# A change to a kernel

A Trainium2 kernel in Tile for eight cores. Each change is traced through the code before it is run; then its result is given, and at the end why.

## The inputs

From the reference program:

~~~python
kernel_name = 'mk_sandwich_d1_jaxref_r8_1482c4'
_drawn_inputs = setup_float32
def setup_float32(seed: int=0):
    np.random.seed(seed)
    _w = jnp.asarray
    def _L0_attn_setup():
        import jax, jax.numpy as jnp
        import numpy as np
        B, N, E = (2, 256, 256)
        H, D = (16, 128)
        BASE = 10000.0
        def rope(t, offset=0):
            d = t.shape[-1]
            pos = jnp.arange(t.shape[1], dtype=jnp.float32) + offset
            inv = BASE ** (-jnp.arange(0, d, 2, dtype=jnp.float32) / d)
            ang = pos[:, None] * inv[None, :]
            cos = jnp.cos(ang)[None, :, None, :]
            sin = jnp.sin(ang)[None, :, None, :]
            t1, t2 = (t[..., :d // 2], t[..., d // 2:])
            return jnp.concatenate([t1 * cos - t2 * sin, t2 * cos + t1 * sin], axis=-1)
        key = jax.random.key(0)
        ks = jax.random.split(key, 6)
        s = lambda k, shape, fan: jax.random.normal(k, shape, jnp.float32) / np.sqrt(fan)
        return {'x': jax.random.normal(ks[0], (B, N, E), jnp.float32), 'Wq': s(ks[1], (H * D, E), E), 'Wkv': s(ks[2], (2 * D, E), E), 'Wkvh': s(ks[3], (2 * H, E), E), 'Wg': s(ks[4], (2 * H, E), E), 'Wout': s(ks[5], (E, H * D), H * D)}
    _L0_attn_in = _L0_attn_setup()
    def _L0_ffn_setup():
        import jax, jax.numpy as jnp
        import numpy as np
        GROUP_SIZE = 64
        def ternary_quant(w_fp32, g=GROUP_SIZE):
            w = w_fp32.astype(jnp.bfloat16)
            w_g = w.reshape(-1, g)
            scale = jnp.clip(jnp.mean(jnp.abs(w_g), axis=-1, keepdims=True), 1e-08, None)
            q = jnp.clip(jnp.round(w_g / scale), -1, 1)
            w_hat = (q * scale).reshape(w.shape)
            return w + jax.lax.stop_gradient(w_hat - w)
        def rms_norm(x):
            eps = jnp.finfo(x.dtype).eps.astype(jnp.float32)
            xf = x.astype(jnp.float32)
            inv = jax.lax.rsqrt(jnp.mean(xf * xf, axis=-1, keepdims=True) + eps)
            return (xf * inv).astype(x.dtype)
        key = jax.random.key(0)
        k1, k2, k3 = jax.random.split(key, 3)
        B, S, D = (2, 256, 256)
        H = 4 * D
        x = jax.random.normal(k1, (B, S, D), dtype=jnp.float32).astype(jnp.bfloat16)
        w_gate_up = jax.random.normal(k2, (2 * H, D), dtype=jnp.float32) * 0.02
        w_proj = jax.random.normal(k3, (D, H), dtype=jnp.float32) * 0.02
        return {'x': x, 'w_gate_up': w_gate_up, 'w_proj': w_proj}
    _L0_ffn_in = _L0_ffn_setup()
    _d = {'L0_attn_x': _L0_attn_in['x'], 'L0_attn_Wq': _L0_attn_in['Wq'], 'L0_attn_Wkv': _L0_attn_in['Wkv'], 'L0_attn_Wkvh': _L0_attn_in['Wkvh'], 'L0_attn_Wg': _L0_attn_in['Wg'], 'L0_attn_Wout': _L0_attn_in['Wout'], 'L0_ffn_w_gate_up': _L0_ffn_in['w_gate_up'], 'L0_ffn_w_proj': _L0_ffn_in['w_proj']}
    _x0 = _d['L0_attn_x']
    _d['L0_attn_x'] = jax.random.normal(jax.random.fold_in(jax.random.key(0), 1), (16, 256, 256), dtype=_x0.dtype)
    del _x0
    return _d
def setup_float32(seed=0):
    import zlib
    import numpy as np
    out = dict(_drawn_inputs(seed))
    spreads = {}
    factors = {}
    for name, (base, spread) in spreads.items():
        noise = np.random.default_rng([zlib.crc32(name.encode()), seed]).standard_normal(out[name].shape)
        drawn = base * np.exp(spread * noise) if base else spread * noise
        out[name] = jnp.asarray(drawn.astype(out[name].dtype))
    for name, factor in factors.items():
        out[name] = (out[name] * factor).astype(out[name].dtype)
    return out
def setup_inputs():
    return {k: jnp.asarray(v).astype(jnp.bfloat16) for k, v in setup_float32(0).items()}
~~~

## The kernel

This version passes the check below.

~~~python
import numpy as np
from concourse import mybir
from concourse.masks import make_identity
BF = mybir.dt.bfloat16
F32 = mybir.dt.float32
AF = mybir.ActivationFunctionType
ALU = mybir.AluOpType
RANKS = ("core_a", "core_b", "hbm")
ALL = [list(range(8))]
B, N, E, H, D = 2, 256, 256, 16, 128
HID = 1024
T = B * N
NT = T // 128
SCALE = 1.0 / float(np.sqrt(D))
def input_shard_spec():
    return {
        "L0_attn_x": (RANKS, None, None),
        "L0_attn_Wout": (RANKS, None),
        "L0_ffn_w_gate_up": (RANKS, None),
        "L0_ffn_w_proj": (RANKS, None),
    }
def rope_tables():
    inv = (10000.0 ** (-np.arange(0, D, 2, dtype=np.float32) / np.float32(D))).astype(np.float32)
    ang = np.arange(N, dtype=np.float32)[None, :] * inv[:, None]
    cos = np.concatenate([np.cos(ang)] * 2, axis=0)
    sin = np.concatenate([np.sin(ang)] * 2, axis=0)
    return np.stack([cos, cos, sin, sin], axis=1).astype(np.float32)
def kernel(tc, ins, outs):
    nc = tc.nc
    import ml_dtypes
    x_d = ins["L0_attn_x"]
    wq_d, wkv_d, wkvh_d, wg_d = (ins["L0_attn_" + k] for k in ("Wq", "Wkv", "Wkvh", "Wg"))
    wout_d, gu_d, wp_d = ins["L0_attn_Wout"], ins["L0_ffn_w_gate_up"], ins["L0_ffn_w_proj"]
    out_d = outs[0]
    tables = nc.inline_tensor(rope_tables().astype(ml_dtypes.bfloat16), name="rope_tables")
    from contextlib import ExitStack
    with ExitStack() as es:
        const = es.enter_context(tc.tile_pool(name="const", bufs=1))
        duo = es.enter_context(tc.tile_pool(name="duo", bufs=2))
        work = es.enter_context(tc.tile_pool(name="work", bufs=3))
        small = es.enter_context(tc.tile_pool(name="small", bufs=4))
        psA = es.enter_context(tc.psum_pool(name="psA", bufs=2))
        psS = es.enter_context(tc.psum_pool(name="psS", bufs=2))
        psO = es.enter_context(tc.psum_pool(name="psO", bufs=3))
        psT = es.enter_context(tc.psum_pool(name="psT", bufs=1))
        pp = es.enter_context(tc.tile_pool(name="pp", bufs=6))
        x_sb = const.tile([128, NT, E], BF, name="x_sb")
        for b in range(B):
            (nc.sync, nc.scalar)[b].dma_start(
                out=x_sb[:, 2 * b : 2 * b + 2, :], in_=x_d[b, :, :].rearrange("(t p) e -> p t e", p=128)
            )
        wq_all = const.tile([128, 8, 2 * E], BF, name="wq_all")
        wq_sb = []
        for i in range(4):
            w = wq_all[:, 2 * i : 2 * i + 2, :].rearrange("p a (c e) -> p (a c) e", e=E)
            nc.sync.dma_start(
                out=w, in_=wq_d[i * 512 : (i + 1) * 512, :].rearrange("(s p) e -> p s e", p=128)
            )
            wq_sb.append(w)
        wkv_sb = const.tile([128, 2, E], BF, name="wkv_sb")
        nc.scalar.dma_start(out=wkv_sb[:], in_=wkv_d[:, :].rearrange("(s p) e -> p s e", p=128))
        wgh_sb = const.tile([64, E], BF, name="wgh_sb")
        nc.scalar.dma_start(out=wgh_sb[0:32, :], in_=wg_d[:, :])
        nc.scalar.dma_start(out=wgh_sb[32:64, :], in_=wkvh_d[:, :])
        ident = const.tile([128, 128], BF, name="ident")
        make_identity(nc, ident[:])
        identf = const.tile([32, 32], F32, name="identf")
        make_identity(nc, identf[:])
        nhalf = const.tile([128, NT], F32, name="nhalf")
        nc.vector.memset(nhalf[:], -0.5)
        ones_b = const.tile([128, 1], BF, name="ones_b")
        nc.vector.memset(ones_b[:], 1.0)
        zeros = const.tile([32, N], F32, name="zeros")
        nc.vector.memset(zeros[:], 0.0)
        tab = const.tile([128, 4, N], BF, name="tab")
        nc.gpsimd.dma_start(out=tab[:], in_=tables[:, :, :])
        cos2 = tab[:, 0:2, :].rearrange("p b n -> p (b n)")
        sin2 = tab[:, 2:4, :].rearrange("p b n -> p (b n)")
        wcat = const.tile([128, 12, 64], BF, name="wcat")
        wcf = wcat[:].rearrange("p g f -> p (g f)")
        nc.gpsimd.dma_start(
            out=wcf[:, 0:512].rearrange("p (s e) -> p s e", s=2), in_=gu_d[:, :].rearrange("(s p) e -> p s e", p=128)
        )
        nc.gpsimd.dma_start(out=wcf[:, 512:768], in_=wp_d[:, :].rearrange("e (j f) -> (e j) f", j=4))
        wo_sb = const.tile([128, 512], BF, name="wo_sb")
        nc.gpsimd.dma_start(out=wo_sb[:], in_=wout_d[:, :].rearrange("e (j f) -> (e j) f", j=4))
        def rsqrt(v, out):
            nc.gpsimd.tensor_tensor(out, v, nhalf[:, 0 : v.shape[1]], op=ALU.pow)
        def stats_of(src, nm, eps):
            st = small.tile([128, 6], F32, name=nm + "_st")
            nc.vector.bn_stats(st[:], src)
            mv = small.tile([128, 2], F32, name=nm + "_mv")
            nc.vector.bn_aggr(mv[:], st[:])
            r = small.tile([128, 1], F32, name=nm + "_r")
            if eps is not None:
                nc.vector.tensor_scalar(r[:], mv[:, 1:2], eps, None, op0=ALU.add)
                rsqrt(r[:], r[:])
            return mv, r
        xn = const.tile([128, NT, E], BF, name="xn")
        xnT = const.tile([128, 2, T], BF, name="xnT")
        for b in range(B):
            mv = small.tile([128, 2, 2], F32, name="mv0")
            for j in range(2):
                st = small.tile([128, 6], F32, name="st0")
                nc.vector.bn_stats(st[:], x_sb[:, 2 * b + j, :])
                nc.vector.bn_aggr(mv[:, j, :], st[:])
            r0 = small.tile([128, 2], F32, name="r0")
            nc.vector.tensor_scalar(r0[:], mv[:, :, 1], 1e-5, None, op0=ALU.add)
            rsqrt(r0[:], r0[:])
            pt = psT.tile([128, 2, N], BF, name="pt")
            for j in range(2):
                t = 2 * b + j
                nc.vector.tensor_scalar(
                    xn[:, t, :], x_sb[:, t, :], mv[:, j, 0:1], r0[:, j : j + 1], op0=ALU.subtract, op1=ALU.mult
                )
                for k in range(2):
                    nc.tensor.transpose(
                        pt[:, k, j * 128 : (j + 1) * 128], xn[:, t, k * 128 : (k + 1) * 128], ident[:]
                    )
            nc.vector.tensor_copy(xnT[:, :, b * N : (b + 1) * N], pt[:])
        wkvT = const.tile([128, 2, 256], BF, name="wkvT")
        wkS = const.tile([128, 2, 128], BF, name="wkS")
        wghT = const.tile([128, 2, 64], BF, name="wghT")
        p1 = psA.tile([128, 2, 512], BF, name="pa")
        for k in range(2):
            nc.tensor.transpose(p1[:, k, 256:320], wgh_sb[:, k * 128 : (k + 1) * 128], ident[0:64, 0:64])
        for s in range(2):
            for k in range(2):
                nc.tensor.transpose(
                    p1[:, k, s * 128 : (s + 1) * 128], wkv_sb[:, s, k * 128 : (k + 1) * 128], ident[:]
                )
        nc.scalar.copy(wghT[:], p1[:, :, 256:320])
        nc.scalar.copy(wkvT[:], p1[:, :, 0:256])
        nc.scalar.mul(wkS[:, :, 0:64], p1[:, :, 64:128], -1.0)
        nc.scalar.copy(wkS[:, :, 64:128], p1[:, :, 0:64])
        wqT = [const.tile([128, 2, 512], BF, name=f"wqT{i}") for i in range(4)]
        def wq_chunk(i):
            pq = psS.tile([128, 2, 512], BF, name="ps")
            for k in range(2):
                for s in range(4):
                    nc.tensor.transpose(
                        pq[:, k, s * 128 : (s + 1) * 128], wq_sb[i][:, s, k * 128 : (k + 1) * 128], ident[:]
                    )
            nc.scalar.copy(wqT[i][:], pq[:])
        pg = psO.tile([32, T], F32, name="po")
        for k in range(2):
            nc.tensor.matmul(pg[:], wghT[:, k, 0:32], xnT[:, k, :], start=k == 0, stop=k == 1)
        ph = psO.tile([32, T], F32, name="po")
        for k in range(2):
            nc.tensor.matmul(ph[:], wghT[:, k, 32:64], xnT[:, k, :], start=k == 0, stop=k == 1)
        sg = const.tile([32, T], F32, name="sg")
        nc.scalar.activation(sg[:], pg[:], AF.Tanh, scale=0.5)
        nc.vector.tensor_scalar(sg[:], sg[:], 0.5, 0.5, op0=ALU.mult, op1=ALU.add)
        dec = const.tile([32, T], F32, name="dec")
        kw = const.tile([32, T], F32, name="kw")
        khT = const.tile([32, T], F32, name="khT")
        kh = const.tile([128, NT, 16], F32, name="kh")
        vh = const.tile([128, NT, 16], F32, name="vh")
        for b in range(B):
            nc.vector.memset(dec[:, b * N : b * N + 1], 1.0)
        def heads_scalars(b):
            o = b * N
            nc.vector.tensor_tensor_scan(
                dec[:, o + 1 : o + N], sg[:, o : o + N - 1], zeros[:, 0 : N - 1], 1.0, op0=ALU.mult, op1=ALU.add
            )
            nc.vector.tensor_tensor(kw[:, o : o + N], ph[:, o : o + N], dec[:, o : o + N], op=ALU.mult)
            nc.vector.tensor_tensor_scan(
                khT[:, o : o + N], kw[:, o : o + N], zeros[:], 0.0, op0=ALU.add, op1=ALU.add
            )
            pk = psO.tile([128, 2, 32], F32, name="po")
            for j in range(2):
                nc.tensor.transpose(pk[:, j, :], khT[:, o + j * 128 : o + (j + 1) * 128], identf[:])
            nc.vector.tensor_scalar(kh[:, 2 * b : 2 * b + 2, :], pk[:, :, 0:16], SCALE, None, op0=ALU.mult)
            nc.vector.tensor_copy(vh[:, 2 * b : 2 * b + 2, :], pk[:, :, 16:32])
        heads_scalars(0)
        kpb = const.tile([128, T], BF, name="kpb")
        ksb = const.tile([128, T], BF, name="ksb")
        for w, dst in ((wkvT, kpb), (wkS, ksb)):
            p_ = psA.tile([128, T], F32, name="pa")
            for k in range(2):
                nc.tensor.matmul(p_[:], w[:, k, 0:128], xnT[:, k, :], start=k == 0, stop=k == 1)
            nc.scalar.copy(dst[:], p_[:])
        kr = const.tile([128, 2, T], BF, name="kr")
        for i, (u, w, op) in enumerate(((cos2, sin2, ALU.add), (sin2, cos2, ALU.subtract))):
            ta = work.tile([128, T], BF, name="ta")
            tb = work.tile([128, T], BF, name="tb")
            nc.vector.tensor_tensor(ta[:], kpb[:], u, op=ALU.mult)
            nc.vector.tensor_tensor(tb[:], ksb[:], w, op=ALU.mult)
            nc.vector.tensor_tensor(kr[:, i, :], ta[:], tb[:], op=op)
        vp = const.tile([128, NT, 128], BF, name="vp")
        pv = psO.tile([128, NT, 128], F32, name="po")
        for t in range(NT):
            for k in range(2):
                nc.tensor.matmul(
                    pv[:, t, :], xnT[:, k, t * 128 : (t + 1) * 128], wkvT[:, k, 128:256], start=k == 0, stop=k == 1
                )
        nc.scalar.copy(vp[:], pv[:])
        V = []
        for t in range(NT):
            v = const.tile([128, H, 129], BF, name=f"V{t}")
            nc.gpsimd.memset(v[:, :, 128:129], 1.0)
            V.append(v)
        def make_v(b, g):
            for t in (2 * b, 2 * b + 1):
                hs = slice(g * 4, g * 4 + 4)
                nc.gpsimd.tensor_tensor(
                    V[t][:, hs, 0:128],
                    vp[:, t, :].unsqueeze(1).to_broadcast([128, 4, 128]),
                    vh[:, t, hs].unsqueeze(2).to_broadcast([128, 4, 128]),
                    op=ALU.mult,
                )
        qc = const.tile([128, H, T], BF, name="qc")
        qs = const.tile([128, H, T], BF, name="qs")
        def q_head(h):
            pq = psA.tile([128, T], F32, name="pa")
            for k in range(2):
                nc.tensor.matmul(
                    pq[:], wqT[h // 4][:, k, (h % 4) * 128 : (h % 4 + 1) * 128], xnT[:, k, :], start=k == 0, stop=k == 1
                )
            qb = work.tile([128, T], BF, name="qb")
            nc.scalar.copy(qb[:], pq[:])
            nc.vector.tensor_tensor(qc[:, h, :], qb[:], cos2, op=ALU.mult)
            nc.vector.tensor_tensor(qs[:, h, :], qb[:], sin2, op=ALU.mult)
        FW = 512 + 256 + 512
        mine = const.tile([128, FW], BF, name="mine")
        every = const.tile([128, 8, FW], BF, name="every")
        def weights_prep():
            asum = small.tile([128, 12], F32, name="asum")
            nc.vector.tensor_reduce(
                asum[:], wcat[:], axis=mybir.AxisListType.X, op=ALU.add, apply_absolute_value=True
            )
            gs = small.tile([128, 12], BF, name="gs")
            nc.vector.tensor_scalar(gs[:], asum[:], 1.0 / 64, 1e-8, op0=ALU.mult, op1=ALU.max)
            thr = small.tile([128, 12], F32, name="thr")
            nc.vector.tensor_scalar(thr[:], gs[:], 257.0 / 512, None, op0=ALU.mult)
            nthr = small.tile([128, 12], F32, name="nthr")
            nc.vector.tensor_scalar(nthr[:], gs[:], -257.0 / 512, None, op0=ALU.mult)
            qp = const.tile([128, 12, 64], BF, name="qp")
            qn = const.tile([128, 12, 64], BF, name="qn")
            thr_b = thr[:].unsqueeze(2).to_broadcast([128, 12, 64])
            nthr_b = nthr[:].unsqueeze(2).to_broadcast([128, 12, 64])
            gs_b = gs[:].unsqueeze(2).to_broadcast([128, 12, 64])
            nc.vector.tensor_tensor(qp[:], wcat[:], thr_b, op=ALU.is_gt)
            nc.vector.tensor_tensor(qn[:], wcat[:], nthr_b, op=ALU.is_lt)
            nc.gpsimd.tensor_tensor(qp[:], qp[:], qn[:], op=ALU.subtract)
            nc.gpsimd.tensor_tensor(qp[:], qp[:], gs_b, op=ALU.mult)
            nc.gpsimd.tensor_tensor(qp[:], qp[:], wcat[:], op=ALU.subtract)
            nc.gpsimd.tensor_tensor(qp[:], qp[:], wcat[:], op=ALU.add)
            qf = qp[:].rearrange("p g f -> p (g f)")
            pw = psT.tile([128, 8, 128], BF, name="pt")
            for s in range(2):
                for k in range(2):
                    nc.tensor.transpose(
                        pw[:, k * 2 + s, :], qf[:, s * 256 + k * 128 : s * 256 + (k + 1) * 128], ident[:]
                    )
            for i in range(2):
                nc.tensor.transpose(pw[:, 4 + i, :], qf[:, 512 + i * 128 : 512 + (i + 1) * 128], ident[:])
            nc.vector.tensor_copy(mine[:, 0:512], pw[:, 0:4, :])
            for i in range(2):
                nc.vector.tensor_copy(
                    mine[:, 512:768].rearrange("p (j i e) -> p i j e", i=2, e=32)[:, i],
                    pw[:, 4 + i, :].rearrange("p (e j) -> p j e", j=4),
                )
        def wout_prep():
            po = psT.tile([128, 8, 128], BF, name="pt")
            for i in range(4):
                nc.tensor.transpose(po[:, i, :], wo_sb[:, i * 128 : (i + 1) * 128], ident[:])
            for i in range(4):
                nc.vector.tensor_copy(
                    mine[:, 768:1280].rearrange("p (j i e) -> p i j e", i=4, e=32)[:, i],
                    po[:, i, :].rearrange("p (e j) -> p j e", j=4),
                )
        def weights_gather():
            with tc.collective(replica_groups=ALL, shared_outs=[every[:]], sems=1) as cc:
                cc.remote_dma_broadcast_einops(every[:], mine[:], remote_sem=cc.sems[0], repeat="R p f -> S p R f")
                cc.wait_inc(cc.sems[0], 16, acquire=[every[:]])
        oT = const.tile([128, H, T], BF, name="oT")
        rec = const.tile([128, B, 2, H], F32, name="rec")
        GROUPS = [(0, 3), (3, 6), (6, 9), (9, 12), (12, 15), (15, 16)]
        def attention(b, before_head):
            t0, t1 = 2 * b, 2 * b + 1
            n0 = b * N
            o_sb = [duo.tile([128, H, D], BF, name="o_sb") for _ in range(2)]
            for lo, hi in GROUPS:
                pos = [psO.tile([128, 3, 129], F32, name="po") for _ in range(2)]
                for h in range(lo, hi):
                    before_head(h)
                    ps = psS.tile([128, 384], F32, name="ps")
                    for k in range(2):
                        q = (qc, qs)[k]
                        nc.tensor.matmul(
                            ps[:, 0:256], kr[:, k, n0 : n0 + 128], q[:, h, n0 : n0 + 256], start=k == 0, stop=k == 1
                        )
                    for k in range(2):
                        q = (qc, qs)[k]
                        nc.tensor.matmul(
                            ps[:, 256:384], kr[:, k, n0 + 128 : n0 + 256], q[:, h, n0 + 128 : n0 + 256],
                            start=k == 0, stop=k == 1,
                        )
                    p = pp.tile([128, 3, 128], BF, name="p")
                    nc.scalar.activation(p[:, 0:2, :], ps[:, 0:256], AF.Exp, scale=kh[:, t0, h : h + 1])
                    nc.scalar.activation(p[:, 2, :], ps[:, 256:384], AF.Exp, scale=kh[:, t1, h : h + 1])
                    nc.gpsimd.affine_select(
                        out=p[:, 0:3:2, :], in_=p[:, 0:3:2, :], pattern=[[0, 2], [1, 128]],
                        compare_op=ALU.is_ge, fill=0.0, base=0, channel_multiplier=-1,
                    )
                    j = h - lo
                    nc.tensor.matmul(pos[0][:, j, :], p[:, 0, :], V[t0][:, h, :], start=True, stop=True)
                    nc.tensor.matmul(pos[1][:, j, :], p[:, 1, :], V[t0][:, h, :], start=True, stop=False)
                    nc.tensor.matmul(pos[1][:, j, :], p[:, 2, :], V[t1][:, h, :], start=False, stop=True)
                n = hi - lo
                for c in range(2):
                    nc.vector.reciprocal(rec[:, b, c, lo:hi], pos[c][:, 0:n, 128])
                    nc.vector.tensor_tensor(
                        o_sb[c][:, lo:hi, :],
                        pos[c][:, 0:n, 0:128],
                        rec[:, b, c, lo:hi].unsqueeze(2).to_broadcast([128, n, 128]),
                        op=ALU.mult,
                    )
                    done = hi // 8 * 8
                    for g in range(lo // 8, done // 8):
                        t = 2 * b + c
                        pt = psT.tile([128, 8, 128], BF, name="pt")
                        for j in range(8):
                            nc.tensor.transpose(pt[:, j, :], o_sb[c][:, g * 8 + j, :], ident[:])
                        nc.scalar.copy(oT[:, g * 8 : (g + 1) * 8, t * 128 : (t + 1) * 128], pt[:])
        x2 = const.tile([128, NT, E], F32, name="x2")
        x2nT = const.tile([128, 2, T], BF, name="x2nT")
        woutT = every[:, :, 768:1280].rearrange("p r (h e) -> p h r e", e=32)
        wpT = every[:, :, 512:768].rearrange("p r (c e) -> p c r e", e=32)
        gath = [wq_all[:], qc[:, 0:8, :]]
        fin = const.tile([128, NT, E], BF, name="fin")
        def post(b):
            for t in (2 * b, 2 * b + 1):
                py = psO.tile([128, 8, 32], F32, name="po")
                for h in range(H):
                    nc.tensor.matmul(
                        py[:], oT[:, h, t * 128 : (t + 1) * 128], woutT[:, h], start=h == 0, stop=h == H - 1
                    )
                pyf = py[:].rearrange("p r e -> p (r e)")
                mv, r = stats_of(pyf, "l1", 1e-5)
                tmp = work.tile([128, E], F32, name="l1t")
                nc.vector.tensor_scalar(tmp[:], pyf, mv[:, 0:1], r[:], op0=ALU.subtract, op1=ALU.mult)
                nc.vector.tensor_tensor(x2[:, t, :], tmp[:], x_sb[:, t, :], op=ALU.add)
                mv, r = stats_of(x2[:, t, :], "l2", 1e-5)
                x2n = work.tile([128, E], BF, name="x2n")
                nc.vector.tensor_scalar(x2n[:], x2[:, t, :], mv[:, 0:1], r[:], op0=ALU.subtract, op1=ALU.mult)
                pt = psT.tile([128, 2, 128], BF, name="pt")
                for k in range(2):
                    nc.tensor.transpose(pt[:, k, :], x2n[:, k * 128 : (k + 1) * 128], ident[:])
                nc.scalar.copy(x2nT[:, :, t * 128 : (t + 1) * 128], pt[:])
            sl = slice(b * N, (b + 1) * N)
            hT = duo.tile([128, 8, N], BF, name="hT")
            hsq = duo.tile([128, 8, N], BF, name="hsq")
            for c in range(8):
                pgu = psA.tile([128, 2, N], F32, name="pa")
                for u in range(2):
                    row = u * HID + c * 128
                    r, off = row // 256, row % 256
                    for k in range(2):
                        nc.tensor.matmul(
                            pgu[:, u, :], every[:, r, k * 256 + off : k * 256 + off + 128], x2nT[:, k, sl],
                            start=k == 0, stop=k == 1,
                        )
                th = work.tile([128, N], F32, name="th")
                nc.scalar.activation(th[:], pgu[:, 0, :], AF.Tanh, scale=0.5)
                s2 = work.tile([128, N], F32, name="s2")
                nc.vector.scalar_tensor_tensor(s2[:], th[:], 1.0, pgu[:, 0, :], op0=ALU.add, op1=ALU.mult)
                nc.vector.tensor_tensor(hT[:, c, :], s2[:], pgu[:, 1, :], op=ALU.mult)
                nc.gpsimd.tensor_tensor(hsq[:, c, :], hT[:, c, :], hT[:, c, :], op=ALU.mult)
            for t in (2 * b, 2 * b + 1):
                ts_ = slice((t % 2) * 128, (t % 2 + 1) * 128)
                py = psO.tile([128, 8, 32], F32, name="po")
                for c in range(8):
                    nc.tensor.matmul(py[:], hT[:, c, ts_], wpT[:, c], start=c == 0, stop=c == 7)
                pss = psT.tile([128, 1], F32, name="pt")
                for c in range(8):
                    nc.tensor.matmul(pss[:], hsq[:, c, ts_], ones_b[:], start=c == 0, stop=c == 7)
                pyf = py[:].rearrange("p r e -> p (r e)")
                mv, r = stats_of(pyf, "l3", None)
                ms = small.tile([128, 1], F32, name="ms")
                nc.vector.tensor_scalar(
                    ms[:], pss[:], 1e-5 / HID, 4e-5 * float(np.finfo(np.float32).eps), op0=ALU.mult, op1=ALU.add
                )
                nc.vector.tensor_tensor(ms[:], ms[:], mv[:, 1:2], op=ALU.add)
                rsqrt(ms[:], r[:])
                tmp = work.tile([128, E], F32, name="l3t")
                nc.vector.tensor_scalar(tmp[:], pyf, mv[:, 0:1], r[:], op0=ALU.subtract, op1=ALU.mult)
                nc.vector.tensor_tensor(fin[:, t, :], tmp[:], x2[:, t, :], op=ALU.add)
        def send(b):
            with tc.collective(replica_groups=ALL, shared_outs=[gath[b]], sems=1) as cc:
                cc.remote_dma_broadcast_einops(
                    gath[b], fin[:, 2 * b : 2 * b + 2, :].rearrange("p t e -> p (t e)"),
                    remote_sem=cc.sems[0], repeat="R p f -> S p R f",
                )
                cc.wait_inc(cc.sems[0], 16, acquire=[gath[b]])
            ov = out_d[:, :, :].rearrange("(r b) (t p) e -> b p r t e", b=2, p=128)
            for half in range(2):
                for t in range(2):
                    nc.sync.dma_start(
                        out=ov[b][:, half * 4 : half * 4 + 4, t, :],
                        in_=gath[b][:, half * 4 : half * 4 + 4, t * E : (t + 1) * E],
                    )
        def b0_head(h):
            if h % 4 == 0:
                make_v(0, h // 4)
            if h + 1 < H:
                q_head(h + 1)
            if h % 4 == 2 and h < 12:
                wq_chunk(h // 4 + 1)
            if h == 6:
                wout_prep()
            if h == 8:
                weights_prep()
            if h == 10:
                weights_gather()
            if h == 11:
                heads_scalars(1)
        def b1_head(h):
            if h % 4 == 0:
                make_v(1, h // 4)
        wq_chunk(0)
        q_head(0)
        attention(0, b0_head)
        post(0)
        send(0)
        attention(1, b1_head)
        post(1)
        send(1)
~~~

## The check

Each version is built for the chip and then run in the instruction-level simulator with its race detector on. The run must end, and the outputs must be finite and agree with the reference within bounds. A version can fail by a data race, a semaphore race, a deadlock, NaN or inf, wrong values, a read of memory that it has not written, or a refusal by the build. The simulator fills memory that was never written with NaN and refuses most reads of bytes that still belong to an earlier tile. Tile gives a tile its slot at its first write; tiles of one tag take their slots in the order in which the code first writes them, while other ready work may be reordered; a deadlock over slots is found when the kernel is built.

## Change 1, to the kernel above

~~~diff
--- before.py
+++ after.py
@@ -49,10 +49,10 @@
             (nc.sync, nc.scalar)[b].dma_start(
                 out=x_sb[:, 2 * b : 2 * b + 2, :], in_=x_d[b, :, :].rearrange("(t p) e -> p t e", p=128)
             )
-        wq_all = const.tile([128, 8, 2 * E], BF, name="wq_all")
+        wq_all = const.tile([128, 16, E], BF, name="wq_all")
         wq_sb = []
         for i in range(4):
-            w = wq_all[:, 2 * i : 2 * i + 2, :].rearrange("p a (c e) -> p (a c) e", e=E)
+            w = wq_all[:, 4 * i : 4 * i + 4, :]
             nc.sync.dma_start(
                 out=w, in_=wq_d[i * 512 : (i + 1) * 512, :].rearrange("(s p) e -> p s e", p=128)
             )
@@ -86,6 +86,10 @@
         nc.gpsimd.dma_start(out=wo_sb[:], in_=wout_d[:, :].rearrange("e (j f) -> (e j) f", j=4))
         def rsqrt(v, out):
             nc.gpsimd.tensor_tensor(out, v, nhalf[:, 0 : v.shape[1]], op=ALU.pow)
+        def bias_of(mv, r, nm):
+            nb = small.tile([128, 1], F32, name=nm + "_nb")
+            nc.vector.tensor_scalar(nb[:], mv[:, 0:1], r[:], -1.0, op0=ALU.mult, op1=ALU.mult)
+            return nb
         def stats_of(src, nm, eps):
             st = small.tile([128, 6], F32, name=nm + "_st")
             nc.vector.bn_stats(st[:], src)
@@ -200,15 +204,16 @@
             v = const.tile([128, H, 129], BF, name=f"V{t}")
             nc.gpsimd.memset(v[:, :, 128:129], 1.0)
             V.append(v)
-        def make_v(b, g):
-            for t in (2 * b, 2 * b + 1):
-                hs = slice(g * 4, g * 4 + 4)
-                nc.gpsimd.tensor_tensor(
-                    V[t][:, hs, 0:128],
-                    vp[:, t, :].unsqueeze(1).to_broadcast([128, 4, 128]),
-                    vh[:, t, hs].unsqueeze(2).to_broadcast([128, 4, 128]),
-                    op=ALU.mult,
-                )
+        def v_dve(t, h):
+            nc.vector.tensor_scalar(V[t][:, h, 0:128], vp[:, t, :], vh[:, t, h : h + 1], None, op0=ALU.mult)
+        def v_pool(t, g):
+            hs = slice(g * 4, g * 4 + 4)
+            nc.gpsimd.tensor_tensor(
+                V[t][:, hs, 0:128],
+                vp[:, t, :].unsqueeze(1).to_broadcast([128, 4, 128]),
+                vh[:, t, hs].unsqueeze(2).to_broadcast([128, 4, 128]),
+                op=ALU.mult,
+            )
         qc = const.tile([128, H, T], BF, name="qc")
         qs = const.tile([128, H, T], BF, name="qs")
         def q_head(h):
@@ -242,10 +247,10 @@
             gs_b = gs[:].unsqueeze(2).to_broadcast([128, 12, 64])
             nc.vector.tensor_tensor(qp[:], wcat[:], thr_b, op=ALU.is_gt)
             nc.vector.tensor_tensor(qn[:], wcat[:], nthr_b, op=ALU.is_lt)
-            nc.gpsimd.tensor_tensor(qp[:], qp[:], qn[:], op=ALU.subtract)
-            nc.gpsimd.tensor_tensor(qp[:], qp[:], gs_b, op=ALU.mult)
-            nc.gpsimd.tensor_tensor(qp[:], qp[:], wcat[:], op=ALU.subtract)
-            nc.gpsimd.tensor_tensor(qp[:], qp[:], wcat[:], op=ALU.add)
+            nc.vector.tensor_tensor(qp[:], qp[:], qn[:], op=ALU.subtract)
+            nc.vector.tensor_tensor(qp[:], qp[:], gs_b, op=ALU.mult)
+            nc.vector.tensor_tensor(qp[:], qp[:], wcat[:], op=ALU.subtract)
+            nc.vector.tensor_tensor(qp[:], qp[:], wcat[:], op=ALU.add)
             qf = qp[:].rearrange("p g f -> p (g f)")
             pw = psT.tile([128, 8, 128], BF, name="pt")
             for s in range(2):
@@ -271,105 +276,138 @@
                     po[:, i, :].rearrange("p (e j) -> p j e", j=4),
                 )
         def weights_gather():
-            with tc.collective(replica_groups=ALL, shared_outs=[every[:]], sems=1) as cc:
+            with tc.collective(replica_groups=ALL, shared_outs=[every[:]], sems=1, stream="w") as cc:
                 cc.remote_dma_broadcast_einops(every[:], mine[:], remote_sem=cc.sems[0], repeat="R p f -> S p R f")
                 cc.wait_inc(cc.sems[0], 16, acquire=[every[:]])
-        oT = const.tile([128, H, T], BF, name="oT")
         rec = const.tile([128, B, 2, H], F32, name="rec")
         GROUPS = [(0, 3), (3, 6), (6, 9), (9, 12), (12, 15), (15, 16)]
-        def attention(b, before_head):
+        oT = [const.tile([128, H, 128], BF, name=f"oT{t}") for t in range(NT)]
+        o_sb = [const.tile([128, H, D], BF, name=f"o_sb{c}") for c in range(2)]
+        def scores(out, b, m, h, n, w):
+            for k in range(2):
+                nc.tensor.matmul(
+                    out, kr[:, k, b * N + m * 128 : b * N + (m + 1) * 128],
+                    (qc, qs)[k][:, h, b * N + n : b * N + n + w], start=k == 0, stop=k == 1,
+                )
+        def causal(ap, cnt):
+            nc.gpsimd.affine_select(
+                out=ap, in_=ap, pattern=[[0, cnt], [1, 128]], compare_op=ALU.is_ge, fill=0.0, base=0,
+                channel_multiplier=-1,
+            )
+        def normalise(b, c, pos, lo, hi):
+            n = hi - lo
+            t = 2 * b + c
+            nc.vector.reciprocal(rec[:, b, c, lo:hi], pos[:, 0:n, 128])
+            nc.vector.tensor_tensor(
+                o_sb[c][:, lo:hi, :],
+                pos[:, 0:n, 0:128],
+                rec[:, b, c, lo:hi].unsqueeze(2).to_broadcast([128, n, 128]),
+                op=ALU.mult,
+            )
+            for g in range(lo // 8, hi // 8):
+                pt = psT.tile([128, 8, 128], BF, name="pt")
+                for j in range(8):
+                    nc.tensor.transpose(pt[:, j, :], o_sb[c][:, g * 8 + j, :], ident[:])
+                nc.scalar.copy(oT[t][:, g * 8 : (g + 1) * 8, :], pt[:])
+        def attention_both(b, before_head):
             t0, t1 = 2 * b, 2 * b + 1
-            n0 = b * N
-            o_sb = [duo.tile([128, H, D], BF, name="o_sb") for _ in range(2)]
             for lo, hi in GROUPS:
                 pos = [psO.tile([128, 3, 129], F32, name="po") for _ in range(2)]
                 for h in range(lo, hi):
                     before_head(h)
                     ps = psS.tile([128, 384], F32, name="ps")
-                    for k in range(2):
-                        q = (qc, qs)[k]
-                        nc.tensor.matmul(
-                            ps[:, 0:256], kr[:, k, n0 : n0 + 128], q[:, h, n0 : n0 + 256], start=k == 0, stop=k == 1
-                        )
-                    for k in range(2):
-                        q = (qc, qs)[k]
-                        nc.tensor.matmul(
-                            ps[:, 256:384], kr[:, k, n0 + 128 : n0 + 256], q[:, h, n0 + 128 : n0 + 256],
-                            start=k == 0, stop=k == 1,
-                        )
+                    scores(ps[:, 0:256], b, 0, h, 0, 256)
+                    scores(ps[:, 256:384], b, 1, h, 128, 128)
                     p = pp.tile([128, 3, 128], BF, name="p")
                     nc.scalar.activation(p[:, 0:2, :], ps[:, 0:256], AF.Exp, scale=kh[:, t0, h : h + 1])
                     nc.scalar.activation(p[:, 2, :], ps[:, 256:384], AF.Exp, scale=kh[:, t1, h : h + 1])
-                    nc.gpsimd.affine_select(
-                        out=p[:, 0:3:2, :], in_=p[:, 0:3:2, :], pattern=[[0, 2], [1, 128]],
-                        compare_op=ALU.is_ge, fill=0.0, base=0, channel_multiplier=-1,
-                    )
+                    causal(p[:, 0:3:2, :], 2)
                     j = h - lo
                     nc.tensor.matmul(pos[0][:, j, :], p[:, 0, :], V[t0][:, h, :], start=True, stop=True)
                     nc.tensor.matmul(pos[1][:, j, :], p[:, 1, :], V[t0][:, h, :], start=True, stop=False)
                     nc.tensor.matmul(pos[1][:, j, :], p[:, 2, :], V[t1][:, h, :], start=False, stop=True)
-                n = hi - lo
                 for c in range(2):
-                    nc.vector.reciprocal(rec[:, b, c, lo:hi], pos[c][:, 0:n, 128])
-                    nc.vector.tensor_tensor(
-                        o_sb[c][:, lo:hi, :],
-                        pos[c][:, 0:n, 0:128],
-                        rec[:, b, c, lo:hi].unsqueeze(2).to_broadcast([128, n, 128]),
-                        op=ALU.mult,
-                    )
-                    done = hi // 8 * 8
-                    for g in range(lo // 8, done // 8):
-                        t = 2 * b + c
-                        pt = psT.tile([128, 8, 128], BF, name="pt")
-                        for j in range(8):
-                            nc.tensor.transpose(pt[:, j, :], o_sb[c][:, g * 8 + j, :], ident[:])
-                        nc.scalar.copy(oT[:, g * 8 : (g + 1) * 8, t * 128 : (t + 1) * 128], pt[:])
+                    normalise(b, c, pos[c], lo, hi)
+        def attention_first(b, between):
+            t0 = 2 * b
+            for lo, hi in GROUPS:
+                between(lo)
+                pos = psO.tile([128, 3, 129], F32, name="po")
+                ps = psS.tile([128, 3, 128], F32, name="ps")
+                p = pp.tile([128, 3, 128], BF, name="p")
+                for h in range(lo, hi):
+                    scores(ps[:, h - lo, :], b, 0, h, 0, 128)
+                    nc.scalar.activation(p[:, h - lo, :], ps[:, h - lo, :], AF.Exp, scale=kh[:, t0, h : h + 1])
+                causal(p[:, 0 : hi - lo, :], hi - lo)
+                for h in range(lo, hi):
+                    nc.tensor.matmul(pos[:, h - lo, :], p[:, h - lo, :], V[t0][:, h, :], start=True, stop=True)
+                normalise(b, 0, pos, lo, hi)
+        def attention_second(b, between):
+            t0, t1 = 2 * b, 2 * b + 1
+            for lo, hi in GROUPS:
+                between(lo)
+                pos = psO.tile([128, 3, 129], F32, name="po")
+                for h in range(lo, hi):
+                    ps = psS.tile([128, 2, 128], F32, name="ps")
+                    p = pp.tile([128, 3, 128], BF, name="p")
+                    for m in range(2):
+                        scores(ps[:, m, :], b, m, h, 128, 128)
+                    for m in range(2):
+                        nc.scalar.activation(p[:, m, :], ps[:, m, :], AF.Exp, scale=kh[:, (t0, t1)[m], h : h + 1])
+                    causal(p[:, 1:2, :], 1)
+                    for m in range(2):
+                        nc.tensor.matmul(
+                            pos[:, h - lo, :], p[:, m, :], V[(t0, t1)[m]][:, h, :], start=m == 0, stop=m == 1
+                        )
+                normalise(b, 1, pos, lo, hi)
         x2 = const.tile([128, NT, E], F32, name="x2")
-        x2nT = const.tile([128, 2, T], BF, name="x2nT")
+        fin = const.tile([128, NT, E], BF, name="fin")
         woutT = every[:, :, 768:1280].rearrange("p r (h e) -> p h r e", e=32)
         wpT = every[:, :, 512:768].rearrange("p r (c e) -> p c r e", e=32)
-        gath = [wq_all[:], qc[:, 0:8, :]]
-        fin = const.tile([128, NT, E], BF, name="fin")
-        def post(b):
-            for t in (2 * b, 2 * b + 1):
-                py = psO.tile([128, 8, 32], F32, name="po")
-                for h in range(H):
-                    nc.tensor.matmul(
-                        py[:], oT[:, h, t * 128 : (t + 1) * 128], woutT[:, h], start=h == 0, stop=h == H - 1
-                    )
-                pyf = py[:].rearrange("p r e -> p (r e)")
-                mv, r = stats_of(pyf, "l1", 1e-5)
-                tmp = work.tile([128, E], F32, name="l1t")
-                nc.vector.tensor_scalar(tmp[:], pyf, mv[:, 0:1], r[:], op0=ALU.subtract, op1=ALU.mult)
-                nc.vector.tensor_tensor(x2[:, t, :], tmp[:], x_sb[:, t, :], op=ALU.add)
-                mv, r = stats_of(x2[:, t, :], "l2", 1e-5)
-                x2n = work.tile([128, E], BF, name="x2n")
-                nc.vector.tensor_scalar(x2n[:], x2[:, t, :], mv[:, 0:1], r[:], op0=ALU.subtract, op1=ALU.mult)
-                pt = psT.tile([128, 2, 128], BF, name="pt")
-                for k in range(2):
-                    nc.tensor.transpose(pt[:, k, :], x2n[:, k * 128 : (k + 1) * 128], ident[:])
-                nc.scalar.copy(x2nT[:, :, t * 128 : (t + 1) * 128], pt[:])
-            sl = slice(b * N, (b + 1) * N)
-            hT = duo.tile([128, 8, N], BF, name="hT")
-            hsq = duo.tile([128, 8, N], BF, name="hsq")
-            for c in range(8):
-                pgu = psA.tile([128, 2, N], F32, name="pa")
+        nb1 = {}
+        def wout_ln(t, dst):
+            py = psO.tile([128, 8, 32], F32, name="po")
+            for h in range(H):
+                nc.tensor.matmul(py[:], oT[t][:, h, :], woutT[:, h], start=h == 0, stop=h == H - 1)
+            pyf = py[:].rearrange("p r e -> p (r e)")
+            mv, r = stats_of(pyf, "l1", 1e-5)
+            nc.vector.scalar_tensor_tensor(x2[:, t, :], pyf, r[:], x_sb[:, t, :], op0=ALU.mult, op1=ALU.add)
+            nb1[t] = bias_of(mv, r, "l1")
+            mv, r = stats_of(x2[:, t, :], "l2", 1e-5)
+            x2n = work.tile([128, E], BF, name="x2n")
+            nc.vector.tensor_scalar(x2n[:], x2[:, t, :], mv[:, 0:1], r[:], op0=ALU.subtract, op1=ALU.mult)
+            pt = psT.tile([128, 2, 128], BF, name="pt")
+            for k in range(2):
+                nc.tensor.transpose(pt[:, k, :], x2n[:, k * 128 : (k + 1) * 128], ident[:])
+            nc.scalar.copy(dst, pt[:])
+        def ffn(ts):
+            W = 128 * len(ts)
+            C = 256 // W
+            x2nT = duo.tile([128, 2, W], BF, name=f"x2nT{W}")
+            for i, t in enumerate(ts):
+                wout_ln(t, x2nT[:, :, i * 128 : (i + 1) * 128])
+            hT = duo.tile([128, 8, W], BF, name=f"hT{W}")
+            hsq = duo.tile([128, 8, W], BF, name=f"hsq{W}")
+            for c0 in range(0, 8, C):
+                pgu = psA.tile([128, 2, C, W], F32, name="pa")
                 for u in range(2):
-                    row = u * HID + c * 128
-                    r, off = row // 256, row % 256
-                    for k in range(2):
-                        nc.tensor.matmul(
-                            pgu[:, u, :], every[:, r, k * 256 + off : k * 256 + off + 128], x2nT[:, k, sl],
-                            start=k == 0, stop=k == 1,
-                        )
-                th = work.tile([128, N], F32, name="th")
-                nc.scalar.activation(th[:], pgu[:, 0, :], AF.Tanh, scale=0.5)
-                s2 = work.tile([128, N], F32, name="s2")
-                nc.vector.scalar_tensor_tensor(s2[:], th[:], 1.0, pgu[:, 0, :], op0=ALU.add, op1=ALU.mult)
-                nc.vector.tensor_tensor(hT[:, c, :], s2[:], pgu[:, 1, :], op=ALU.mult)
-                nc.gpsimd.tensor_tensor(hsq[:, c, :], hT[:, c, :], hT[:, c, :], op=ALU.mult)
-            for t in (2 * b, 2 * b + 1):
-                ts_ = slice((t % 2) * 128, (t % 2 + 1) * 128)
+                    for c in range(C):
+                        row = u * HID + (c0 + c) * 128
+                        r, off = row // 256, row % 256
+                        for k in range(2):
+                            nc.tensor.matmul(
+                                pgu[:, u, c, :], every[:, r, k * 256 + off : k * 256 + off + 128], x2nT[:, k, :],
+                                start=k == 0, stop=k == 1,
+                            )
+                th = work.tile([128, C, W], F32, name="th")
+                nc.scalar.activation(th[:], pgu[:, 0], AF.Tanh, scale=0.5)
+                s2 = work.tile([128, C, W], F32, name="s2")
+                nc.vector.scalar_tensor_tensor(s2[:], th[:], 1.0, pgu[:, 0], op0=ALU.add, op1=ALU.mult)
+                hc = hT[:, c0 : c0 + C, :]
+                nc.vector.tensor_tensor(hc, s2[:], pgu[:, 1], op=ALU.mult)
+                nc.gpsimd.tensor_tensor(hsq[:, c0 : c0 + C, :], hc, hc, op=ALU.mult)
+            for i, t in enumerate(ts):
+                ts_ = slice(i * 128, (i + 1) * 128)
                 py = psO.tile([128, 8, 32], F32, name="po")
                 for c in range(8):
                     nc.tensor.matmul(py[:], hT[:, c, ts_], wpT[:, c], start=c == 0, stop=c == 7)
@@ -384,46 +422,48 @@
                 )
                 nc.vector.tensor_tensor(ms[:], ms[:], mv[:, 1:2], op=ALU.add)
                 rsqrt(ms[:], r[:])
-                tmp = work.tile([128, E], F32, name="l3t")
-                nc.vector.tensor_scalar(tmp[:], pyf, mv[:, 0:1], r[:], op0=ALU.subtract, op1=ALU.mult)
-                nc.vector.tensor_tensor(fin[:, t, :], tmp[:], x2[:, t, :], op=ALU.add)
-        def send(b):
-            with tc.collective(replica_groups=ALL, shared_outs=[gath[b]], sems=1) as cc:
+                nb = bias_of(mv, r, "l3")
+                nc.vector.tensor_tensor(nb[:], nb[:], nb1[t][:], op=ALU.add)
+                x2b = work.tile([128, E], F32, name="x2b")
+                nc.vector.tensor_scalar(x2b[:], x2[:, t, :], nb[:], None, op0=ALU.add)
+                nc.vector.scalar_tensor_tensor(fin[:, t, :], pyf, r[:], x2b[:], op0=ALU.mult, op1=ALU.add)
+        def send(ts):
+            k = len(ts)
+            got = nc.dram_tensor(f"got{ts[0]}", [8, 128, k * E], BF)
+            with tc.collective(replica_groups=ALL, shared_outs=[got[:]], sems=1, stream=f"s{ts[0]}") as cc:
                 cc.remote_dma_broadcast_einops(
-                    gath[b], fin[:, 2 * b : 2 * b + 2, :].rearrange("p t e -> p (t e)"),
-                    remote_sem=cc.sems[0], repeat="R p f -> S p R f",
-                )
-                cc.wait_inc(cc.sems[0], 16, acquire=[gath[b]])
-            ov = out_d[:, :, :].rearrange("(r b) (t p) e -> b p r t e", b=2, p=128)
-            for half in range(2):
-                for t in range(2):
-                    nc.sync.dma_start(
-                        out=ov[b][:, half * 4 : half * 4 + 4, t, :],
-                        in_=gath[b][:, half * 4 : half * 4 + 4, t * E : (t + 1) * E],
-                    )
+                    got[:, :, :], fin[:, ts[0] : ts[0] + k, :].rearrange("p t e -> p (t e)"),
+                    remote_sem=cc.sems[0], repeat="R p f -> S R p f",
+                )
+                cc.wait_inc(cc.sems[0], 16, acquire=[got[:]])
+            ov = out_d[:, :, :].rearrange("(r b) (t p) e -> b t r p e", b=2, p=128)
+            for i, t in enumerate(ts):
+                nc.sync.dma_start(out=ov[t // 2, t % 2], in_=got[:, :, i * E : (i + 1) * E])
         def b0_head(h):
-            if h % 4 == 0:
-                make_v(0, h // 4)
             if h + 1 < H:
                 q_head(h + 1)
+            for t in range(2):
+                v_dve(t, h)
+            if h == 0:
+                heads_scalars(1)
+            if h % 2 == 0:
+                v_pool(2 + (h // 2) % 2, h // 4)
             if h % 4 == 2 and h < 12:
                 wq_chunk(h // 4 + 1)
             if h == 6:
                 wout_prep()
             if h == 8:
                 weights_prep()
-            if h == 10:
+            if h == 12:
                 weights_gather()
-            if h == 11:
-                heads_scalars(1)
-        def b1_head(h):
-            if h % 4 == 0:
-                make_v(1, h // 4)
         wq_chunk(0)
         q_head(0)
-        attention(0, b0_head)
-        post(0)
-        send(0)
-        attention(1, b1_head)
-        post(1)
-        send(1)
+        attention_both(0, b0_head)
+        attention_first(1, lambda lo: None)
+        ffn([0, 1])
+        send([0, 1])
+        attention_second(1, lambda lo: None)
+        ffn([2])
+        send([2])
+        ffn([3])
+        send([3])
~~~

### Trace

1. Hunks in order.
 - `wq_all` becomes [128,16,E]; the `wq_sb` slices become direct.
 - `bias_of` is new: tags `l1_nb` and `l3_nb` in `small`.
 - `make_v` splits into `v_dve` (VectorE, per head) and `v_pool` (GpSimd, four heads).
 - Four `qp` operations move from GpSimd to VectorE.
 - `weights_gather` gets `stream="w"`.
 - `oT` becomes four tiles; `o_sb` becomes two const tiles.
 - Attention splits into `attention_both`, `attention_first` and `attention_second`.
 - `post` becomes `wout_ln` plus `ffn(ts)`, with `duo` tags named by W and the mean term deferred.
 - `send` gathers into DRAM tensors `got0`, `got2`, `got3`, on streams.
 - `b0_head` moves `heads_scalars(1)` to h=0 and the gather to h=12.

2. `wq_all`. The old slice `2*i:2*i+2` of 512-element rows and the new `4*i:4*i+4` of 256-element rows cover the same 2048 bytes per partition. `wq_sb[i][:, s, ...]` still has s in 0..3. The former use of `wq_all` and `qc` as gather targets is gone, so the wait on their readers is no longer needed.

3. Is every V element written before use? `v_dve(t, h)` runs for t=0,1 in `before_head(h)`, ahead of that head's V matmuls. `v_pool(2 + (h // 2) % 2, h // 4)` at even h gives (2,0) at h=0, (3,0) at h=2, (2,1) at h=4, (3,1) at h=6, (2,2) at h=8, (3,2) at h=10, (2,3) at h=12, (3,3) at h=14. All eight groups appear. Column 128 comes from the memset. `vh[:, 2:4]` is written by `heads_scalars(1)`, traced at h=0 before `v_pool(2, 0)`. The scalar operand `vh[:, t, h:h+1]` is [128,1] fp32, which VectorE takes.

4. Can moving `heads_scalars(1)` to h=0 block on `psO` slots? With three slots, first writes run pg, ph, pk(b=0), pv, pk(b=1), pos[0], pos[1]. `pg` ends after Tanh and its slot goes to `pv`. pk(b=0) ends after the `kh` and `vh` copies, so pk(b=1) has a slot while `ph` is held. `ph` has its last read in the `kw` product, which precedes the pk(b=1) transposes. The two pos tiles then take slots freed by `pv` and `ph`. No tile waits for a later one.

5. The `qp` operations on VectorE: all operands are SBUF and start at partition 0; each result is rounded to bf16 in `qp` as before. `weights_prep` at h=8 and `wout_prep` at h=6 fill `mine` 0:768 and 768:1280, before the gather at h=12.

6. `attention_both`: `scores(ps[:,0:256], b, 0, h, 0, 256)` uses kr columns n0..n0+128 and q columns n0..n0+256; the second call uses key block 1 and queries 128..255. The operands equal the old ones. The mask on `p[:, 0:3:2, :]` with count 2 is the old pattern.

7. `attention_first(1)`. Group (0,3): ps is 3*128*4 = 1536 bytes, one bank. Each head runs start at k=0 and stop at k=1, then Exp reads it. Does the next head's start spoil the previous head? The Trainium skill's PSUM page says `first_mm` clears bits over the bank but not data, and the earlier head has no further accumulation, so its values stand. Exp against the next head's matmul in one bank is two engines on one tile, which Tile serialises by bank. `causal(p[:, 0:n, :], n)` touches only written slots; group (15,16) has n=1. Each V matmul has start and stop together.

8. `attention_second(1)`. For each head, m=0 is key block 0 with queries 128..255, unmasked; m=1 is the diagonal, masked through `p[:, 1:2, :]`. `pos[:, h-lo, :]` opens at m=0 and closes at m=1 before the next head's start on that tile. The scale is `kh[:, (t0, t1)[m], h]`, matching the key block. p slot 2 is neither written nor read.

9. `normalise` with `range(lo // 8, hi // 8)`: (6,9) gives g=0, (15,16) gives g=1, the others none. Heads 0..7 and 8..15 are in `o_sb[c]` by then. `o_sb[0]` is rewritten for b=1 after the b=0 transposes; both are accesses of one const tile, so the overwrite is a tracked dependency. `oT[t]` is complete for t=0,1 before `ffn([0,1])`, t=2 after `attention_first`, t=3 after `attention_second`.

10. Is deferring the mean sound? x2 now holds y·r + x, missing nb1 = -mean·r, one constant per row. The l2 normalisation subtracts its row mean, so the constant cancels. `fin` = y3·r3 + x2 + (nb3 + nb1), the old result. `nb1[t]` takes four `l1_nb` buffers for four t, so none is recycled. `bias_of(mv, r, "l3")` follows `rsqrt(ms[:], r[:])`, so r is written. Each `scalar_tensor_tensor` has one PSUM tensor input (`pyf`) and one SBUF input.

11. `ffn`. W=256 gives C=1, W=128 gives C=2; `pgu` is 2*256*4 = 2048 bytes, one bank. For c0=2, c=1, u=1: row 1024+384=1408, r=5, off=128, correct. The last row, 1920, gives r=7, off=128. The (u,c) groups finish one after another. `x2nT` columns are all written by `wout_ln`.

12. Space. Growth: `x2nT` +1024, `hT128` and `hsq128` +8192, `l1t` and `l3t` minus 6144, `x2b` +3072, nb +256; net 6400. Full sum with 32-byte padding: const 152128, duo 27648, work 19968, small 2816, pp 4608; total 207168. The skill's SBUF page leaves about 208 KiB (224-16), a margin of about 5,700 bytes. Any temporary inside `make_identity` is not printed. PSUM stays 2+2+3+1 = 8 banks.

13. `send`. `got` is [8,128,k*E], filled by "S R p f", and read as [8,128,E] into `ov[t // 2, t % 2]`, shape [r,p,e]. For t=3: b=1, second half, correct. Could a peer write `got` while an earlier reader uses it? Each `got` is written once by one collective. Could the read precede arrival? `cc.wait_inc(cc.sems[0], 16, acquire=[got[:]])` precedes the DMA and names the same bytes. `fin[:, ts]` is not rewritten after its send. The semantics of `stream` are not printed, and the Trainium skill does not say; the names w, s0, s2, s3 are distinct and every core issues them in one order.

14. Weighing: no printed line gives a fault. The riskiest new access is the read of DRAM `got` filled by remote cores; the `wait_inc` with `acquire=[got[:]]` closes it. Behind it stand the unseen stream handling and the space margin. The forecast is that the version passes.

Verdict before the run: it passes the check (chance of passing: 77 in 100).

### Result

The version passed the check.

## Why change 1 passed

A near version read memory that it had not written, or went out of bounds:

~~~text
concourse.bass_interp.WorkerFailure: Worker process crashed during simulation: 1 (exit code 1), 2 (exit code 1), 3 (exit code 1), 4 (exit code 1), 5 (exit code 1), 6 (exit code 1), 7 (exit code 1), 8 (exit code 1)
Worker 1 raised RuntimeError: Attempt to read data for sbuf tensor vh_226 (id: 40) accessed memory that's uninitialized
(The other workers' errors are in this exception's `raised`, and on stderr.)
~~~

From that version to this one:

~~~diff
--- before.py
+++ after.py
@@ -445,4 +445,6 @@
             for t in range(2):
                 v_dve(t, h)
+            if h == 0:
+                heads_scalars(1)
             if h % 2 == 0:
                 v_pool(2 + (h // 2) % 2, h // 4)
@@ -455,6 +457,4 @@
             if h == 12:
                 weights_gather()
-            if h == 1:
-                heads_scalars(1)
         wq_chunk(0)
         q_head(0)
~~~

The riskiest spot is `v_pool(2 + (h // 2) % 2, h // 4)`. At h=0 it is `v_pool(2, 0)`, which reads `vh[:, 2, 0:4]`. Only `heads_scalars(1)` writes `vh[:, 2:4, :]`, and it now stands two lines earlier, under `if h == 0:`. Tile orders a read after the writes that come before it in the code, so the pool multiply waits for that `tensor_copy`.

In the near version the call stood at the end of `b0_head` under `if h == 1:`, after the h=0 read. A later write gives an earlier read nothing to wait for. The run reported "sbuf tensor vh_226 ... uninitialized". The message names no instruction, but the code leaves only `v_pool(2, 0)` at h=0. `v_dve(0, h)` and `v_dve(1, h)` read columns that `heads_scalars(0)` had filled, and `v_pool(3, 0)` at h=2 comes after the h=1 call.

The original kernel called `heads_scalars(1)` at h=11 and was safe because its `make_v(1, ...)` ran only in `attention(1, b1_head)`. The rule comes from the code order, and the near run's message shows it.

On a chip. No chip run of this version is shown, and a pass in the simulator leaves that open.

The trace in hindsight. The forecast was right. Step 3 decided it: `vh[:, 2:4]` "is written by `heads_scalars(1)`, traced at h=0 before `v_pool(2, 0)`", with all eight pool groups listed correctly. Step 12 recounts: 152128 + 27648 + 19968 + 2816 + 4608 = 207168, margin about 5,700. Its unseen `make_identity` temporary, and step 13's unprinted meaning of `stream`, were left-out facts; the pass shows that neither made the build or the simulator fail here, and does not say what `stream` means. Step 4's `psO` order, with `pk` for b=1 first written ahead of both `pos` tiles, held.

To carry over. When a change moves consumers of a per-batch result into an earlier loop, list the first trip's reads by index and check that the call writing those columns stands before them in that same trip.
